# A change to a kernel

A Trainium2 kernel in raw Bass. Each change is traced through the code before it is run; then its result is given, and at the end why.

## The inputs

The reference program's inputs, by name, type and shape:

~~~text
x: float32 [3125, 256]
src: int32 [50000]
dst: int32 [50000]
edge_type_8: int32 [50000]
edge_weight: float32 [50000]
L0_gnn_weight: float32 [256, 256]
L0_gnn_bias: float32 [256]
L1_gnn_weight: float32 [8, 256, 256]
L1_gnn_bias: float32 [256]
~~~

## The kernel

This version passes the check below.

~~~python
import concourse.bass as bass
from concourse import mybir
from contextlib import ExitStack
def gnn_kernel(nc, x, src, dst, etype, ew, w0, b0, w1, b1, out):
    f32, i32 = mybir.dt.float32, mybir.dt.int32
    bf16, f16 = mybir.dt.bfloat16, mybir.dt.float16
    ALU = mybir.AluOpType
    ACT = mybir.ActivationFunctionType
    AX = mybir.AxisListType
    ds = bass.ds
    P = 128
    N, D = x.shape
    E = src.shape[0]
    R = w1.shape[0]
    KC = D // P
    NB = -(-N // P)
    NFULL = N // P
    NREST = N - NFULL * P
    NP = NB * P
    EP = 125
    EC = E // EP
    T = -(-E // P) + NB
    U = 16
    AHEAD = 8
    TI = T // U
    CI = EC // U
    assert EP * EC == E and TI * U == T and CI * U == EC and CI == NB and TI == CI + 1
    TU = 5
    assert NB % TU == 0 and D == KC * P and P == 128
    SR = 8
    G = 4
    FR = 4
    RF = 4
    NSF = (5, 2)
    EPS = 1e-5
    KEY_LOW = 16
    table0 = nc.dram_tensor("table0", [NP, D], f32, kind="Internal").ap()
    table1 = nc.dram_tensor("table1", [R * NP, D], f32, kind="Internal").ap()
    tables = (table0, table1)
    ctx = ExitStack()
    with ctx:
        def sb(name, shape, dt=f32):
            return ctx.enter_context(nc.sbuf_tensor(name, shape, dt))
        def sem(name):
            return ctx.enter_context(nc.semaphore(name))
        iota_p = sb("iota_p", [P, P])
        iota_g16 = sb("iota_g16", [P, P, G], f16)
        iota_t16 = sb("iota_t16", [P, T], f16)
        part = sb("part", [P, 1])
        ident = sb("ident", [P, P])
        before = sb("before", [P, P])
        upto = sb("upto", [NB, NB])
        ones = sb("ones", [P, P])
        zeros16 = sb("zeros16", [P, T], bf16)
        bias0 = sb("bias0", [P, D])
        bias1 = sb("bias1", [P, D])
        w0_sb = sb("w0_sb", [P, KC, D])
        x_sb = sb("x_sb", [P, NB, D])
        x1_sb = sb("x1_sb", [P, NB, D])
        agg1 = x_sb
        st_sum = sb("st_sum", [P, NB])
        st_sq = sb("st_sq", [P, NB])
        st_mean = sb("st_mean", [P, NB])
        st_std = sb("st_std", [P, NB])
        rstd = sb("rstd", [P, NB])
        shift = sb("shift", [P, NB])
        bn6 = sb("bn6", [P, NB, 6])
        eps_t = sb("eps_t", [P, 1])
        h_ring = sb("h_ring", [P, TU, D])
        hT_ring = sb("hT_ring", [P, TU, KC, P])
        src_i = sb("src_i", [EP, EC], i32)
        dst_i = sb("dst_i", [EP, EC], i32)
        type_i = sb("type_i", [EP, EC], i32)
        ew_f = sb("ew_f", [EP, EC])
        ew16 = [sb(f"ew16_{i}", [EP, EC], bf16) for i in range(3)]
        tmp_i = sb("tmp_i", [EP, EC], i32)
        tmp_f = sb("tmp_f", [EP, EC])
        row_f = sb("row_f", [EP, EC])
        bucket = sb("bucket", [EP, EC], f16)
        key_lo = sb("key_lo", [EP, EC])
        hi16 = [sb(f"hi16_{i}", [EP, EC], f16) for i in range(2)]
        lo16 = [sb(f"lo16_{i}", [EP, EC], f16) for i in range(2)]
        pos_t = [sb(f"pos_t{i}", [EP, EC]) for i in range(2)]
        pos_p = [sb(f"pos_p{i}", [EP, EC], f16) for i in range(2)]
        mask_mem = sb("mask_mem", [P, NB * EC], bf16)
        mask = mask_mem[0:EP, :].rearrange("p (b c) -> p b c", b=NB)
        w1_sb = mask_mem[:, 0:2 * KC * R * D].bitcast(f32).rearrange("p (k r d) -> p k r d", k=KC, r=R)
        scan = sb("scan", [P, P * 80])
        scan3 = scan[0:EP, 0:NB * EC].rearrange("p (b c) -> p b c", b=NB)
        stage1 = scan[:, 0:TU * R * D].rearrange("p (u r d) -> p u r d", u=TU, r=R)
        row_tot = sb("row_tot", [EP, NB])
        tot_i = sb("tot_i", [P, NB], i32)
        tiles_f = sb("tiles_f", [P, NB])
        tile_end = sb("tile_end", [P, NB])
        offs = sb("offs", [P, NB])
        col_i = sb("col_i", [NB, 1], i32)
        col_f = sb("col_f", [NB, 1])
        col_end = sb("col_end", [NB, 1])
        ended = h_ring[0:NB, 1:TU, :].rearrange("p u d -> p (u d)")[:, 0:T]
        tile_off = [sb(f"tile_off{i}", [1, T], i32) for i in range(2)]
        oh_t = sb("oh_t", [EP, SR, T], bf16)
        oh_p = sb("oh_p", [EP, FR, P, G], f16)
        idx = [sb(f"idx{i}", [P, T], i32) for i in range(2)]
        local = [sb(f"local{i}", [P, T]) for i in range(2)]
        ew_s = sb("ew_s", [P, T])
        idx_ring = sb("idx_ring", [P, U], i32)
        rows = sb("rows", [P, U, D])
        oh_f = [sb(f"oh_f{k}", [EP, FR, P, G], f16)[:, :, :, :] for k in range(2)] + [
            rows[0:EP, 4 * k:4 * k + 4, :].bitcast(bf16).rearrange("p (r u) d -> p r (u d)", r=FR)
            .rearrange("p r (m g) -> p r m g", g=G) for k in range(3)]
        oh_m = sb("oh_m", [P, U, P])
        free0 = oh_m[:, :, :].rearrange("p u m -> p (u m)")
        scratch = (free0, scan)
        bank = [ctx.enter_context(nc.psum_tensor(f"bank{i}", [P, 512], f32)) for i in range(8)]
        def transposed(u):
            return bank[(0, 1, 2, 5, 6)[u]][:, 0:D].rearrange("p (k n) -> p k n", k=KC)
        def table_bank(g):
            return bank[3 + g % 2]
        RANK = bank[7]
        MSG0, MSGN = 2, 4
        G1 = R // 2
        assert G1 == 4
        s_const = sem("s_const")
        s_ident = sem("s_ident")
        s_edges = sem("s_edges")
        s_x = sem("s_x")
        s_w = sem("s_w")
        s_bias = sem("s_bias")
        s_dve = sem("s_dve")
        s_act = sem("s_act")
        s_mask = sem("s_mask")
        s_scan = sem("s_scan")
        s_rowtot = [sem(f"s_rowtot{i}") for i in range(2)]
        s_total = [sem(f"s_total{i}") for i in range(2)]
        s_colend = [sem(f"s_colend{i}") for i in range(2)]
        s_colcum = [sem(f"s_colcum{i}") for i in range(2)]
        s_ended = [sem(f"s_ended{i}") for i in range(2)]
        s_tilerow = [sem(f"s_tilerow{i}") for i in range(2)]
        s_ohp = sem("s_ohp")
        s_sortready = sem("s_sortready")
        s_sortfree = sem("s_sortfree")
        s_sorted = [sem(f"s_sorted{i}") for i in range(2)]
        s_decoded = [sem(f"s_decoded{i}") for i in range(2)]
        s_stats = [sem(f"s_stats{i}") for i in range(2)]
        s_std = [sem(f"s_std{i}") for i in range(2)]
        s_norm = [sem(f"s_norm{i}") for i in range(2)]
        s_h = [sem(f"s_h{i}") for i in range(2)]
        s_tp = [sem(f"s_tp{i}") for i in range(2)]
        s_hT = [sem(f"s_hT{i}") for i in range(2)]
        s_mm = [sem(f"s_mm{i}") for i in range(2)]
        s_staged = [sem(f"s_staged{i}") for i in range(2)]
        s_stored0 = sem("s_stored0")
        s_stored1 = [sem(f"s_stored1_{u}") for u in range(TU)]
        s_bankfree = [sem(f"s_bankfree{i}") for i in range(2)]
        s_agg = [sem(f"s_agg{i}") for i in range(2)]
        s_idx = sem("s_idx")
        s_gather = [sem(f"s_gather{u}") for u in range(U)]
        s_ohm = sem("s_ohm")
        s_ohw = sem("s_ohw")
        s_msg = sem("s_msg")
        s_acc = sem("s_acc")
        s_final = sem("s_final")
        s_out = sem("s_out")
        s_place = sem("s_place")
        block = ctx.enter_context(nc.Block())
        @block.sync
        def _(sp):
            def edges(a):
                return a.rearrange("(p c) -> p c", p=EP)
            sp.dma_start(dst_i[:, :], edges(dst)).then_inc(s_edges, 16)
            sp.dma_start(src_i[:, :], edges(src)).then_inc(s_edges, 16)
            sp.dma_start(type_i[:, :], edges(etype)).then_inc(s_edges, 16)
            sp.dma_start(ew_f[:, :], edges(ew)).then_inc(s_edges, 16)
            sp.wait_ge(s_const, 2)
            sp.dma_start(x_sb[0:NREST, NFULL, :], x[NFULL * P:N, :]).then_inc(s_x, 16)
            sp.dma_start(x_sb[:, 0:NFULL, :],
                         x[0:NFULL * P, :].rearrange("(b p) d -> p b d", p=P)).then_inc(s_x, 16)
            sp.dma_start(w0_sb[:, :, :], w0.rearrange("(k p) d -> p k d", p=P)).then_inc(s_w, 16)
            sp.dma_start(bias0[:, :], b0.partition_broadcast(P)).then_inc(s_bias, 16)
            sp.dma_start(bias1[:, :], b1.partition_broadcast(P)).then_inc(s_bias, 16)
            with sp.Fori(0, NB) as b:
                sp.wait_ge(s_staged[0], b + 1)
                sp.dma_start(table0[ds(b * P, P), :], x1_sb[:, ds(b, 1), :]).then_inc(s_stored0, 16)
            sp.wait_ge(s_place, 1)
            for k in range(KC):
                sp.dma_start(w1_sb[:, k, :, :],
                             w1[:, k * P:(k + 1) * P, :].rearrange("r p d -> p r d")).then_inc(s_w, 16)
            table1_rows = table1.rearrange("(r n) d -> n r d", r=R)
            with sp.Fori(0, NB // TU) as i:
                for u in range(TU):
                    sp.wait_ge(s_bankfree[1], i * (TU * G1) + (u + 1) * G1)
                    sp.dma_start(table1_rows[ds(i * (TU * P) + u * P, P), :, :],
                                 stage1[:, u, :, :]).then_inc(s_stored1[u], 16)
            sp.wait_ge(s_final, 1)
            sp.dma_start(out[0:NFULL * P, :].rearrange("(b p) d -> p b d", p=P),
                         x1_sb[:, 0:NFULL, :]).then_inc(s_out, 16)
            sp.dma_start(out[NFULL * P:N, :], x1_sb[0:NREST, NFULL, :]).then_inc(s_out, 16)
            sp.wait_ge(s_out, 32)
        @block.gpsimd
        def _(pool):
            allow = dict(allow_small_or_imprecise_dtypes=True)
            nc.gpsimd.iota(iota_p[:, :], pattern=[[1, P]], base=0, channel_multiplier=0, **allow)
            nc.gpsimd.iota(iota_g16[:, :, :], pattern=[[1, P], [0, G]], base=0, channel_multiplier=0, **allow)
            nc.gpsimd.iota(iota_t16[:, :], pattern=[[1, T]], base=0, channel_multiplier=0, **allow)
            nc.gpsimd.iota(part[:, :], pattern=[[0, 1]], base=0, channel_multiplier=1, **allow)
            nc.gpsimd.memset(zeros16[:, :], 0.0)
            nc.gpsimd.memset(eps_t[:, :], EPS)
            nc.gpsimd.memset(ones[:, :], 1.0).then_inc(s_const, 1)
            nc.gpsimd.memset(x_sb[:, NFULL, :], 0.0).then_inc(s_const, 1)
            for layer in range(2):
                if layer == 0:
                    pool.wait_ge(s_stored0, 16 * NB)
                else:
                    for u in range(TU):
                        pool.wait_ge(s_stored1[u], 16 * (NB // TU))
                with pool.Fori(0, TI) as i:
                    for u in range(U):
                        if u % RF == 0:
                            pool.wait_ge(s_idx, i * (U // RF) + (u // RF + layer * (T // RF) + 1))
                            pool.nop(nofuse=True)
                        pool.indirect_dma_start(
                            out=rows[:, u, :], out_offset=None, in_=tables[layer][:, :],
                            in_offset=bass.IndirectOffsetOnAxis(ap=idx_ring[:, u:u + 1], axis=0),
                        ).then_inc(s_gather[u], 16)
        @block.scalar
        def _(act):
            steps = [0]
            def step(ins):
                steps[0] += 1
                ins.then_inc(s_act, 1)
                act.wait_ge(s_act, steps[0])
            act.wait_ge(s_x, 32)
            act.wait_ge(s_const, 2)
            with act.Fori(0, NB) as b:
                nc.scalar.activation(x1_sb[:, ds(b, 1), :], x_sb[:, ds(b, 1), :], ACT.Identity, scale=-1.0 / D,
                                     accum_out=st_mean[:, ds(b, 1)]).then_inc(s_stats[0], 1)
            act.wait_ge(s_stats[0], NB)
            with act.Fori(0, NB) as b:
                nc.scalar.activation(x1_sb[:, ds(b, 1), :], x_sb[:, ds(b, 1), :], ACT.Square,
                                     bias=st_mean[:, ds(b, 1)],
                                     accum_out=st_sq[:, ds(b, 1)]).then_inc(s_stats[0], 1)
            act.wait_ge(s_stats[0], 2 * NB)
            nc.scalar.activation(st_std[:, :], st_sq[:, :], ACT.Sqrt, bias=eps_t[:, 0:1],
                                 scale=1.0 / D).then_inc(s_std[0], 1)
            act.wait_ge(s_norm[0], 1)
            with act.Fori(0, NB) as b:
                nc.scalar.activation(h_ring[:, 0, :], x_sb[:, ds(b, 1), :], ACT.Relu, bias=shift[:, ds(b, 1)],
                                     scale=rstd[:, ds(b, 1)]).then_inc(s_h[0], 1)
                act.wait_ge(s_tp[0], b + 1)
                nc.scalar.activation(hT_ring[:, 0, :, :], transposed(3), ACT.Copy).then_inc(s_hT[0], 1)
                act.wait_ge(s_mm[0], b + 1)
                nc.scalar.activation(x1_sb[:, ds(b, 1), :], bank[6][:, 0:D], ACT.Copy).then_inc(s_staged[0], 1)
            def refill(layer, u, t):
                nc.scalar.activation(idx_ring[:, u:u + RF], idx[layer][:, ds(t, RF)], ACT.Copy).then_inc(s_idx, 1)
            def feed(layer, i, last):
                for u in range(U):
                    if layer == 0 and not (last and u + AHEAD >= U):
                        if u % AHEAD == 0:
                            act.wait_ge(s_ohm, i * (U // AHEAD) + (u // AHEAD + 2))
                        scaled((u + AHEAD) % U, i * U + (u + AHEAD))
                    if u % RF == RF - 1 and not last:
                        act.wait_ge(s_msg, i * U + (u + 1 + layer * T))
                        refill(layer, u + 1 - RF, i * U + (u + 1 - RF + U))
            def scaled(u, t):
                nc.scalar.activation(oh_m[:, u, :], oh_m[:, u, :], ACT.Copy,
                                     scale=ew_s[:, ds(t, 1)]).then_inc(s_ohw, 1)
            for layer in range(2):
                if layer == 1:
                    act.wait_ge(s_stats[1], 1)
                    nc.scalar.activation(st_std[:, :], st_sq[:, :], ACT.Sqrt, bias=eps_t[:, 0:1],
                                         scale=1.0 / D).then_inc(s_std[1], 1)
                    act.wait_ge(s_norm[1], 1)
                    for u in range(TU):
                        nc.scalar.activation(h_ring[:, u, :], x1_sb[:, u, :], ACT.Relu, bias=shift[:, u:u + 1],
                                             scale=rstd[:, u:u + 1]).then_inc(s_h[1], 1)
                    def hidden_group(i, last):
                        for u in range(TU):
                            act.wait_ge(s_tp[1], i * TU + (u + 1))
                            if not isinstance(i, int) or i > 0:
                                act.wait_ge(s_mm[1], i * (TU * G1) + (u + 1 - TU) * G1)
                            nc.scalar.activation(hT_ring[:, u, :, :], transposed(u),
                                                 ACT.Copy).then_inc(s_hT[1], 1)
                            if not last:
                                b = i * TU + (u + TU)
                                nc.scalar.activation(h_ring[:, u, :], x1_sb[:, ds(b, 1), :], ACT.Relu,
                                                     bias=shift[:, ds(b, 1)],
                                                     scale=rstd[:, ds(b, 1)]).then_inc(s_h[1], 1)
                    hidden_group(0, False)
                    with act.Fori(1, NB // TU - 1) as i:
                        hidden_group(i, False)
                    hidden_group(NB // TU - 1, True)
                act.wait_ge(s_decoded[layer], 1)
                if layer == 1:
                    act.wait_ge(s_msg, T)
                for u in range(0, U, RF):
                    refill(layer, u, u)
                if layer == 0:
                    act.wait_ge(s_ohm, 1)
                    for u in range(AHEAD):
                        scaled(u, u)
                with act.Fori(0, TI - 1) as i:
                    feed(layer, i, False)
                feed(layer, TI - 1, True)
        @block.vector
        def _(dve):
            steps = [0]
            def step(ins):
                steps[0] += 1
                ins.then_inc(s_dve, 1)
                dve.wait_ge(s_dve, steps[0])
            V = nc.vector
            dve.sem_inc(s_acc, 1)
            dve.wait_ge(s_const, 1)
            V.tensor_scalar(before[:, :], iota_p[:, :], part[:, 0:1], None, ALU.is_gt)
            V.tensor_scalar(upto[:, :], iota_p[0:NB, 0:NB], part[0:NB, 0:1], None, ALU.is_ge)
            step(V.tensor_scalar(ident[:, :], iota_p[:, :], part[:, 0:1], None, ALU.is_equal))
            V.sem_inc(s_ident, 1)
            def keys(layer):
                key_hi = pos_t[layer]
                node, other = (dst_i, src_i) if layer == 0 else (src_i, dst_i)
                step(V.tensor_scalar(tmp_i[:, :], node[:, :], 7, None, ALU.logical_shift_right))
                step(V.tensor_copy(bucket[:, :], tmp_i[:, :]))
                step(V.tensor_scalar(tmp_i[:, :], node[:, :], P - 1, None, ALU.bitwise_and))
                step(V.tensor_copy(key_lo[:, :], tmp_i[:, :]))
                if layer == 0:
                    step(V.tensor_copy(row_f[:, :], other[:, :]))
                else:
                    step(V.tensor_copy(row_f[:, :], type_i[:, :]))
                    step(V.tensor_copy(tmp_f[:, :], other[:, :]))
                    step(V.scalar_tensor_tensor(row_f[:, :], row_f[:, :], float(NP), tmp_f[:, :],
                                                ALU.mult, ALU.add))
                step(V.tensor_copy(tmp_i[:, :], row_f[:, :]))
                step(V.tensor_scalar(tmp_i[:, :], tmp_i[:, :], 4, None, ALU.logical_shift_right))
                step(V.tensor_copy(key_hi[:, :], tmp_i[:, :]))
                step(V.scalar_tensor_tensor(tmp_f[:, :], key_hi[:, :], -float(KEY_LOW), row_f[:, :],
                                            ALU.mult, ALU.add))
                step(V.tensor_scalar(hi16[layer][:, :], key_hi[:, :], 1.0, None, ALU.add))
                step(V.scalar_tensor_tensor(lo16[layer][:, :], tmp_f[:, :], float(P), key_lo[:, :],
                                            ALU.mult, ALU.add))
            def masks(b):
                return V.tensor_scalar(mask[:, ds(b, 1), :], bucket[:, :], b_col(b), None, ALU.is_equal)
            def totals(layer):
                step(V.tensor_copy(row_tot[:, :], scan3[:, :, EC - 1]))
                V.sem_inc(s_rowtot[layer], 1)
                dve.wait_ge(s_total[layer], 1)
                step(V.tensor_scalar(tiles_f[:, :], RANK[:, 0:NB], float(P - 1), None, ALU.add))
                step(V.tensor_copy(tot_i[:, :], tiles_f[:, :]))
                step(V.tensor_scalar(tot_i[:, :], tot_i[:, :], 7, None, ALU.logical_shift_right))
                step(V.tensor_copy(tiles_f[:, :], tot_i[:, :]))
                step(V.tensor_tensor_scan(tile_end[:, :], tiles_f[:, :], tiles_f[:, :], 0.0,
                                          ALU.add, ALU.max))
                step(V.tensor_tensor(tile_end[:, :], tile_end[:, :], tiles_f[:, :], ALU.subtract))
                step(V.tensor_scalar(tile_end[:, :], tile_end[:, :], float(P), -1.0, ALU.mult, ALU.add))
                step(V.tensor_tensor(offs[0:EP, :], tile_end[0:EP, :], RANK[0:EP, 32:32 + NB], ALU.add))
                step(V.tensor_scalar(col_f[:, :], RANK[0:NB, 64:65], float(P - 1), None, ALU.add))
                step(V.tensor_copy(col_i[:, :], col_f[:, :]))
                step(V.tensor_scalar(col_i[:, :], col_i[:, :], 7, None, ALU.logical_shift_right))
                V.tensor_copy(col_f[:, :], col_i[:, :]).then_inc(s_colend[layer], 1)
                dve.wait_ge(s_colcum[layer], 1)
                step(V.tensor_copy(col_end[:, :], RANK[0:NB, 65:66]))
                V.tensor_scalar(ended, iota_t16[0:NB, :], col_end[:, 0:1], None,
                                ALU.is_ge).then_inc(s_ended[layer], 1)
                dve.wait_ge(s_tilerow[layer], 1)
                step(V.tensor_scalar(tile_off[layer][:, :], RANK[0:1, 0:T], float(NB - 1), float(D),
                                     ALU.min, ALU.mult))
            def place_block(b):
                return V.scalar_tensor_tensor(scan3[:, ds(b, 1), :], scan3[:, ds(b, 1), :], offs[0:EP, ds(b, 1)],
                                              mask[:, ds(b, 1), :], ALU.add, ALU.mult)
            def positions(layer):
                step(V.tensor_reduce(tmp_f[:, :], scan3.rearrange("p b c -> p c b"), AX.X, ALU.add))
                step(V.tensor_copy(tmp_i[:, :], tmp_f[:, :]))
                step(V.tensor_scalar(tmp_i[:, :], tmp_i[:, :], 7, None, ALU.logical_shift_right))
                step(V.tensor_copy(pos_t[layer][:, :], tmp_i[:, :]))
                step(V.scalar_tensor_tensor(pos_p[layer][:, :], pos_t[layer][:, :], -float(P), tmp_f[:, :],
                                            ALU.mult, ALU.add))
            b_tab = iota_p
            def b_col(b):
                return b_tab[0:EP, ds(b, 1)]
            def scan_block(b):
                m = mask[:, ds(b, 1), :].rearrange("p a c -> p (a c)")
                s = scan3[:, ds(b, 1), :].rearrange("p a c -> p (a c)")
                return V.tensor_tensor_scan(s, m, m, 0.0, ALU.add, ALU.max)
            def sort_fields(layer, i, u):
                c = i * U + u
                r = u // G % FR
                own = [EP, P, G]
                def cols(a):
                    return a[:, ds(c, G)].rearrange("p (m g) -> p m g", m=1).broadcast_to(own)
                V.tensor_tensor(oh_p[:, r, :, :], iota_g16[0:EP, :, :], cols(pos_p[layer]),
                                ALU.is_equal).then_inc(s_ohp, 1)
                dve.wait_ge(s_ohp, i * (U // G) + (u // G + 1 + layer * (EC // G)))
                for k, f in enumerate([hi16[layer], lo16[layer]] + (ew16 if layer == 0 else [])):
                    V.tensor_tensor(oh_f[k][:, r, :, :], oh_p[:, r, :, :], cols(f), ALU.mult)
            def sort_tile(layer, c, u, n1):
                dve.wait_ge(s_sortfree, n1)
                V.tensor_scalar(oh_t[:, u % SR, :], iota_t16[0:EP, :], pos_t[layer][:, ds(c, 1)], None,
                                ALU.is_equal).then_inc(s_sortready, 1)
            def decode(layer, bk):
                dve.wait_ge(s_sorted[layer], 1)
                dec_i, dec_j = (scratch[layer][:, k * T:(k + 1) * T].bitcast(i32) for k in (0, 1))
                dec_f, dec_g = (scratch[layer][:, k * T:(k + 1) * T] for k in (2, 3))
                step(V.tensor_copy(dec_i, bank[bk + 1][:, 0:T]))
                step(V.tensor_scalar(dec_j, dec_i, 7, None, ALU.logical_shift_right))
                step(V.tensor_copy(dec_f, dec_j))
                step(V.tensor_scalar(dec_j, dec_i, P - 1, None, ALU.bitwise_and))
                step(V.tensor_copy(local[layer][:, :], dec_j))
                step(V.scalar_tensor_tensor(dec_f, bank[bk][:, 0:T], float(KEY_LOW), dec_f,
                                            ALU.mult, ALU.add))
                step(V.tensor_scalar(dec_f, dec_f, -float(KEY_LOW), 0.0, ALU.add, ALU.max))
                step(V.tensor_scalar(dec_g, bank[bk][:, 0:T], 0.0, -2.0 * P, ALU.is_equal, ALU.mult))
                step(V.tensor_tensor(local[layer][:, :], local[layer][:, :], dec_g, ALU.add))
                if layer == 0:
                    step(V.tensor_copy(dec_g, bank[bk + 2][:, 0:T]))
                    step(V.tensor_tensor(dec_g, dec_g, bank[bk + 3][:, 0:T], ALU.add))
                    step(V.tensor_tensor(ew_s[:, :], dec_g, bank[bk + 4][:, 0:T], ALU.add))
                step(V.tensor_copy(idx[layer][:, :], dec_f))
                V.sem_inc(s_decoded[layer], 1)
            def one_hots(layer, t, u):
                own = [P, AHEAD, P]
                V.tensor_tensor(oh_m[:, u:u + AHEAD, :],
                                iota_p[:, :].rearrange("p (a m) -> p a m", a=1).broadcast_to(own),
                                local[layer][:, ds(t, AHEAD)].rearrange("p (a m) -> p a m", m=1).broadcast_to(own),
                                ALU.is_equal).then_inc(s_ohm, 1)
            dve.wait_ge(s_edges, 64)
            keys(0)
            step(V.tensor_copy(ew16[0][:, :], ew_f[:, :]))
            step(V.tensor_tensor(tmp_f[:, :], ew_f[:, :], ew16[0][:, :], ALU.subtract))
            step(V.tensor_copy(ew16[1][:, :], tmp_f[:, :]))
            step(V.tensor_tensor(ew16[2][:, :], tmp_f[:, :], ew16[1][:, :], ALU.subtract))
            with dve.Fori(0, NB) as b:
                masks(b).then_inc(s_mask, 1)
            dve.wait_ge(s_mask, NB)
            with dve.Fori(0, NB) as b:
                scan_block(b).then_inc(s_scan, 1)
            dve.wait_ge(s_scan, NB)
            totals(0)
            with dve.Fori(0, NB) as b:
                place_block(b).then_inc(s_scan, 1)
            dve.wait_ge(s_scan, 2 * NB)
            positions(0)
            dve.wait_ge(s_std[0], 1)
            step(V.reciprocal(rstd[:, :], st_std[:, :]))
            step(V.tensor_tensor(shift[:, :], st_mean[:, :], rstd[:, :], ALU.mult))
            V.sem_inc(s_norm[0], 1)
            keys(1)
            with dve.Fori(0, CI) as i:
                for u in range(U):
                    if u % G == 0:
                        sort_fields(0, i, u)
                    sort_tile(0, i * U + u, u, i * U + (u + 1))
                masks(i).then_inc(s_mask, 1)
                dve.wait_ge(s_mask, i + (NB + 1))
                scan_block(i).then_inc(s_scan, 1)
            dve.wait_ge(s_scan, 3 * NB)
            decode(0, 0)
            dve.wait_ge(s_x, 32)
            dve.wait_ge(s_bias, 32)
            dve.wait_ge(s_stored0, 16 * NB)
            V.tensor_tensor(x1_sb[:, :, :], x_sb[:, :, :],
                            bias0[:, :].rearrange("p (b d) -> p b d", b=1).broadcast_to([P, NB, D]), ALU.add)
            one_hots(0, 0, 0)
            totals(1)
            with dve.Fori(0, NB) as b:
                place_block(b).then_inc(s_scan, 1)
            dve.wait_ge(s_scan, 4 * NB)
            V.sem_inc(s_place, 1)
            positions(1)
            def accumulate(layer, t, u, n):
                acc = (x1_sb if layer == 0 else agg1)[:, :, :].rearrange("p b d -> p (b d)")
                off = dve.value_load(tile_off[layer][0:1, ds(t, 1)], min_val=0, max_val=(NB - 1) * D)
                dve.wait_ge(s_msg, n + 1)
                dve.wait_ge(s_acc, n + 1)
                V.tensor_tensor(acc[:, ds(off, D)], acc[:, ds(off, D)], bank[MSG0 + u % MSGN][:, 0:D],
                                ALU.add).then_inc(s_acc, 1)
            def message_group(layer, i, last, sort):
                for u in range(U):
                    t = i * U + u
                    n = i * U + (u + layer * T)
                    if sort and u % G == 0:
                        sort_fields(1, i, u)
                    if sort:
                        sort_tile(1, t, u, n + (EC + 1))
                    if u % AHEAD == 0 and not (last and u + AHEAD == U):
                        one_hots(layer, i * U + (u + AHEAD), (u + AHEAD) % U)
                    accumulate(layer, t, u, n)
            with dve.Fori(0, CI) as i:
                message_group(0, i, False, True)
            decode(1, 0)
            message_group(0, TI - 1, True, False)
            dve.wait_ge(s_acc, T + 1)
            with dve.Fori(0, NB) as b:
                V.bn_stats(bn6[:, ds(b, 1), :], x1_sb[:, ds(b, 1), :]).then_inc(s_agg[0], 1)
            dve.wait_ge(s_agg[0], NB)
            step(V.tensor_tensor(st_mean[:, :], bn6[:, :, 1], bn6[:, :, 4], ALU.add))
            step(V.tensor_tensor(st_sum[:, :], bn6[:, :, 1], bn6[:, :, 4], ALU.subtract))
            step(V.tensor_tensor(st_sum[:, :], st_sum[:, :], st_sum[:, :], ALU.mult))
            step(V.tensor_tensor(st_sq[:, :], bn6[:, :, 2], bn6[:, :, 5], ALU.add))
            step(V.scalar_tensor_tensor(st_sq[:, :], st_sum[:, :], D / 4.0, st_sq[:, :], ALU.mult, ALU.add))
            V.sem_inc(s_stats[1], 1)
            dve.wait_ge(s_std[1], 1)
            step(V.reciprocal(rstd[:, :], st_std[:, :]))
            step(V.scalar_tensor_tensor(shift[:, :], st_mean[:, :], -0.5, rstd[:, :], ALU.mult, ALU.mult))
            V.sem_inc(s_norm[1], 1)
            def stage_group(i, first):
                for u in range(TU):
                    if not first:
                        dve.wait_ge(s_stored1[u], i * 16)
                    for g in range(G1):
                        dve.wait_ge(s_mm[1], i * (TU * G1) + (u * G1 + g + 1))
                        last = V.tensor_copy(stage1[:, u, 2 * g:2 * g + 2, :].rearrange("p r d -> p (r d)"),
                                             table_bank(g)[:, :])
                        last.then_inc(s_bankfree[1], 1)
            V.tensor_copy(agg1[:, :, :],
                          bias1[:, :].rearrange("p (b d) -> p b d", b=1).broadcast_to([P, NB, D]))
            stage_group(0, True)
            with dve.Fori(1, NB // TU) as i:
                stage_group(i, False)
            one_hots(1, 0, 0)
            with dve.Fori(0, TI - 1) as i:
                message_group(1, i, False, False)
            message_group(1, TI - 1, True, False)
            dve.wait_ge(s_acc, 2 * T + 1)
            V.scalar_tensor_tensor(x1_sb[:, :, :], agg1[:, :, :], 0.0, x1_sb[:, :, :],
                                   ALU.max, ALU.add).then_inc(s_final, 1)
        @block.tensor
        def _(pe):
            TE = nc.tensor
            pe.sem_inc(s_sortfree, SR)
            def rank_products(layer):
                if layer == 0:
                    pe.wait_ge(s_const, 1)
                    pe.wait_ge(s_ident, 1)
                pe.wait_ge(s_rowtot[layer], 1)
                kw = dict(start=True, stop=True)
                TE.matmul(RANK[:, 0:NB], ones[0:EP, :], row_tot[:, :], **kw)
                TE.matmul(RANK[:, 32:32 + NB], before[0:EP, :], row_tot[:, :], **kw)
                TE.matmul(RANK[0:NB, 64:65], row_tot[:, :], ones[0:EP, 0:1], **kw).then_inc(s_total[layer], 1)
                pe.wait_ge(s_colend[layer], 1)
                TE.matmul(RANK[0:NB, 65:66], upto[:, :], col_f[:, :], **kw).then_inc(s_colcum[layer], 1)
                pe.wait_ge(s_ended[layer], 1)
                TE.matmul(RANK[0:1, 0:T], ones[0:NB, 0:1], ended, **kw).then_inc(s_tilerow[layer], 1)
            def transposes(i, u, first):
                pe.wait_ge(s_h[1], i * TU + (u + 1))
                if not first:
                    pe.wait_ge(s_hT[1], i * TU + (u + 1 - TU))
                for k in range(KC):
                    last = TE.transpose(transposed(u)[:, k, :], h_ring[:, u, k * P:(k + 1) * P], ident[:, :])
                last.then_inc(s_tp[1], 1)
            def table_rows(i, u, first):
                pe.wait_ge(s_hT[1], i * TU + (u + 1))
                for g in range(G1):
                    if not (first and u == 0 and g < 2):
                        pe.wait_ge(s_bankfree[1], i * (TU * G1) + (u * G1 + g + 1 - 2))
                    for k in range(KC):
                        last = TE.matmul(table_bank(g)[:, :], hT_ring[:, u, k, :],
                                         w1_sb[:, k, 2 * g:2 * g + 2, :].rearrange("p r d -> p (r d)"),
                                         start=(k == 0), stop=(k == KC - 1))
                    last.then_inc(s_mm[1], 1)
            def table():
                pe.wait_ge(s_w, 16 * (1 + KC))
                for u in range(TU):
                    transposes(0, u, True)
                for u in range(TU):
                    table_rows(0, u, True)
                    transposes(1, u, False)
                with pe.Fori(1, NB // TU - 1) as i:
                    for u in range(TU):
                        table_rows(i, u, False)
                        transposes(i + 1, u, False)
                for u in range(TU):
                    table_rows(NB // TU - 1, u, False)
            def sort_edges(layer, kind):
                for k in range(NSF[layer]):
                    last = TE.matmul(bank[k][:, 0:T], zeros16[0:EP, 0:P], zeros16[0:EP, :],
                                     start=(kind == "open"), stop=(kind == "close"))
                if kind == "close":
                    last.then_inc(s_sorted[layer], 1)
            def sort_tile(layer, u, n1):
                pe.wait_ge(s_sortready, n1)
                for k in range(NSF[layer]):
                    last = TE.matmul(bank[k][:, 0:T], oh_f[k][:, u // G % FR, :, u % G], oh_t[:, u % SR, :],
                                     start=False, stop=False)
                last.then_inc(s_sortfree, 1)
            def message(layer, i, u, first):
                n1 = i * U + (u + 1 + layer * T)
                if layer == 0:
                    pe.wait_ge(s_ohw, n1)
                else:
                    pe.wait_ge(s_ohm, i * (U // AHEAD) + (u // AHEAD + 1 + T // AHEAD))
                pe.wait_ge(s_gather[u], i * 16 + 16 * (1 + layer * TI))
                if not (first and u < MSGN and layer == 0):
                    pe.wait_ge(s_acc, i * U + (u + 2 - MSGN + layer * T))
                TE.matmul(bank[MSG0 + u % MSGN][:, 0:D], oh_m[:, u, :], rows[:, u, :],
                          start=True, stop=True).then_inc(s_msg, 1)
            rank_products(0)
            pe.wait_ge(s_w, 16)
            sort_edges(0, "open")
            with pe.Fori(0, CI) as i:
                for u in range(U):
                    sort_tile(0, u, i * U + (u + 1))
                    if u == 4:
                        pe.wait_ge(s_h[0], i + 1)
                        for k in range(KC):
                            last = TE.transpose(transposed(3)[:, k, :], h_ring[:, 0, k * P:(k + 1) * P],
                                                ident[:, :])
                        last.then_inc(s_tp[0], 1)
                    if u == 10:
                        pe.wait_ge(s_hT[0], i + 1)
                        for k in range(KC):
                            last = TE.matmul(bank[6][:, 0:D], hT_ring[:, 0, k, :], w0_sb[:, k, :],
                                             start=(k == 0), stop=(k == KC - 1))
                        last.then_inc(s_mm[0], 1)
            sort_edges(0, "close")
            rank_products(1)
            pe.wait_ge(s_decoded[0], 1)
            sort_edges(1, "open")
            def group(layer, i, first, sort):
                for u in range(U):
                    message(layer, i, u, first)
                    if sort:
                        sort_tile(1, u, i * U + (EC + u + 1))
            group(0, 0, True, True)
            with pe.Fori(1, CI) as i:
                group(0, i, False, True)
            sort_edges(1, "close")
            group(0, TI - 1, False, False)
            table()
            group(1, 0, True, False)
            with pe.Fori(1, TI) as i:
                group(1, i, False, False)
_INS = ['x', 'src', 'dst', 'edge_type_8', 'edge_weight', 'L0_gnn_weight', 'L0_gnn_bias', 'L1_gnn_weight', 'L1_gnn_bias']
_OUTS = [((3125, 256), 'float32')]
def kernel(**inputs):
    import numpy as _np
    import concourse.bacc as _bacc
    from concourse import mybir as _mybir
    from concourse.bass_utils import run_bass_kernel_spmd as _run
    nc = _bacc.Bacc("TRN2", target_bir_lowering=False, num_devices=1)
    arrays, args = {}, []
    for name in _INS:
        a = _np.ascontiguousarray(inputs[name])
        arrays[f"in_{name}_dram"] = a
        args.append(nc.dram_tensor(f"in_{name}_dram", a.shape, _mybir.dt.from_np(a.dtype), kind="ExternalInput").ap())
    for i, (shape, dtype) in enumerate(_OUTS):
        dt = _mybir.dt.from_np(_np.dtype(dtype))
        args.append(nc.dram_tensor(f"out_{i}_dram", shape, dt, kind="ExternalOutput").ap())
    gnn_kernel(nc, *args)
    r = _run(nc, [arrays], core_ids=[0])
    return r.results[0]["out_0_dram"]
~~~

## The check

Each version is built for the chip and then run in the instruction-level simulator with its race detector on. The run must end, and the outputs must be finite and agree with the reference within bounds. A version can fail by a data race, a semaphore race, a deadlock, NaN or inf, wrong values, a read of memory that it has not written, or a refusal by the build. The simulator fills memory that was never written with NaN and refuses most reads of bytes that still belong to an earlier tile.

## Change 1, to the kernel above

~~~diff
--- before.py
+++ after.py
@@ -29,7 +29,11 @@
     assert NB % TU == 0 and D == KC * P and P == 128
     SR = 8
     G = 4
-    FR = 4
+    EC0 = EC // 2
+    U0 = EC0 // NB
+    assert U0 * NB == EC0 and U0 == 2 * G
+    LAG = 4
+    FR = 2
     RF = 4
     NSF = (5, 2)
     EPS = 1e-5
@@ -37,6 +41,7 @@
     table0 = nc.dram_tensor("table0", [NP, D], f32, kind="Internal").ap()
     table1 = nc.dram_tensor("table1", [R * NP, D], f32, kind="Internal").ap()
     tables = (table0, table1)
+    scattered = nc.dram_tensor("scattered", [P * T, 2], f32, kind="Internal").ap()
     ctx = ExitStack()
     with ctx:
         def sb(name, shape, dt=f32):
@@ -106,8 +111,14 @@
         idx_ring = sb("idx_ring", [P, U], i32)
         rows = sb("rows", [P, U, D])
         oh_f = [sb(f"oh_f{k}", [EP, FR, P, G], f16)[:, :, :, :] for k in range(2)] + [
-            rows[0:EP, 4 * k:4 * k + 4, :].bitcast(bf16).rearrange("p (r u) d -> p r (u d)", r=FR)
+            rows[0:EP, 2 * k:2 * k + 2, :].bitcast(bf16).rearrange("p (r u) d -> p r (u d)", r=FR)
             .rearrange("p r (m g) -> p r m g", g=G) for k in range(3)]
+        back = rows[:, 8:12, :].rearrange("p u d -> p (u d)")[:, 0:2 * T].rearrange("p (t k) -> p t k", k=2)
+        spare = hT_ring[0:EP, 1:TU, :, :].rearrange("p u k m -> p (u k m)")
+        pay = spare[:, 0:2 * EC0].rearrange("p (c k) -> p c k", k=2)
+        place = spare[:, 2 * EC0:3 * EC0].bitcast(i32)
+        pay_ring = sb("pay_ring", [EP, U0, 2])
+        place_ring = sb("place_ring", [EP, U0], i32)
         oh_m = sb("oh_m", [P, U, P])
         free0 = oh_m[:, :, :].rearrange("p u m -> p (u m)")
         scratch = (free0, scan)
@@ -117,7 +128,9 @@
         def table_bank(g):
             return bank[3 + g % 2]
         RANK = bank[7]
-        MSG0, MSGN = 2, 4
+        def message_bank(u):
+            return bank[2 + u // 2 % 4][:, u % 2 * D:(u % 2 + 1) * D]
+        RING = 8
         G1 = R // 2
         assert G1 == 4
         s_const = sem("s_const")
@@ -162,6 +175,12 @@
         s_final = sem("s_final")
         s_out = sem("s_out")
         s_place = sem("s_place")
+        s_zero = sem("s_zero")
+        s_zeroed = sem("s_zeroed")
+        s_pay = sem("s_pay")
+        s_payring = sem("s_payring")
+        s_scat = [sem(f"s_scat{u}") for u in range(U0)]
+        s_back = sem("s_back")
         block = ctx.enter_context(nc.Block())
         @block.sync
         def _(sp):
@@ -171,6 +190,10 @@
             sp.dma_start(src_i[:, :], edges(src)).then_inc(s_edges, 16)
             sp.dma_start(type_i[:, :], edges(etype)).then_inc(s_edges, 16)
             sp.dma_start(ew_f[:, :], edges(ew)).then_inc(s_edges, 16)
+            sp.wait_ge(s_zero, 1)
+            sp.dma_start(scattered.rearrange("(p a t) k -> p a (t k)", p=P, a=4),
+                         zeros16[:, :].bitcast(f32).rearrange("p (a t) -> p a t", a=1)
+                         .broadcast_to([P, 4, T // 2])).then_inc(s_zeroed, 16)
             sp.wait_ge(s_const, 2)
             sp.dma_start(x_sb[0:NREST, NFULL, :], x[NFULL * P:N, :]).then_inc(s_x, 16)
             sp.dma_start(x_sb[:, 0:NFULL, :],
@@ -181,6 +204,9 @@
             with sp.Fori(0, NB) as b:
                 sp.wait_ge(s_staged[0], b + 1)
                 sp.dma_start(table0[ds(b * P, P), :], x1_sb[:, ds(b, 1), :]).then_inc(s_stored0, 16)
+            for u in range(U0):
+                sp.wait_ge(s_scat[u], 16 * NB)
+            sp.dma_start(back, scattered.rearrange("(p t) k -> p t k", p=P)).then_inc(s_back, 16)
             sp.wait_ge(s_place, 1)
             for k in range(KC):
                 sp.dma_start(w1_sb[:, k, :, :],
@@ -203,10 +229,30 @@
             nc.gpsimd.iota(iota_g16[:, :, :], pattern=[[1, P], [0, G]], base=0, channel_multiplier=0, **allow)
             nc.gpsimd.iota(iota_t16[:, :], pattern=[[1, T]], base=0, channel_multiplier=0, **allow)
             nc.gpsimd.iota(part[:, :], pattern=[[0, 1]], base=0, channel_multiplier=1, **allow)
-            nc.gpsimd.memset(zeros16[:, :], 0.0)
+            nc.gpsimd.memset(zeros16[:, :], 0.0).then_inc(s_zero, 1)
             nc.gpsimd.memset(eps_t[:, :], EPS)
             nc.gpsimd.memset(ones[:, :], 1.0).then_inc(s_const, 1)
             nc.gpsimd.memset(x_sb[:, NFULL, :], 0.0).then_inc(s_const, 1)
+            def scatter_columns(i, first):
+                for u in range(U0):
+                    if u % G == 0:
+                        if not first:
+                            for v in range(u, u + G):
+                                pool.wait_ge(s_scat[v], i * 16)
+                        nc.gpsimd.tensor_copy(pay_ring[:, u:u + G, :], pay[:, ds(i * U0 + u, G), :])
+                        nc.gpsimd.tensor_copy(place_ring[:, u:u + G],
+                                              place[:, ds(i * U0 + u, G)]).then_inc(s_payring, 1)
+                        pool.wait_ge(s_payring, i * (U0 // G) + (u // G + 1))
+                        pool.nop(nofuse=True)
+                    pool.indirect_dma_start(
+                        out=scattered[:, :],
+                        out_offset=bass.IndirectOffsetOnAxis(ap=place_ring[:, u:u + 1], axis=0),
+                        in_=pay_ring[:, u, :], in_offset=None).then_inc(s_scat[u], 16)
+            pool.wait_ge(s_zeroed, 16)
+            pool.wait_ge(s_pay, 1)
+            scatter_columns(0, True)
+            with pool.Fori(1, NB) as i:
+                scatter_columns(i, False)
             for layer in range(2):
                 if layer == 0:
                     pool.wait_ge(s_stored0, 16 * NB)
@@ -381,14 +427,15 @@
                 s = scan3[:, ds(b, 1), :].rearrange("p a c -> p (a c)")
                 return V.tensor_tensor_scan(s, m, m, 0.0, ALU.add, ALU.max)
             def sort_fields(layer, i, u):
-                c = i * U + u
+                c = i * (U if layer else U0) + u
                 r = u // G % FR
+                dve.wait_ge(s_sortfree, c + (SR - G + layer * EC0))
                 own = [EP, P, G]
                 def cols(a):
                     return a[:, ds(c, G)].rearrange("p (m g) -> p m g", m=1).broadcast_to(own)
                 V.tensor_tensor(oh_p[:, r, :, :], iota_g16[0:EP, :, :], cols(pos_p[layer]),
                                 ALU.is_equal).then_inc(s_ohp, 1)
-                dve.wait_ge(s_ohp, i * (U // G) + (u // G + 1 + layer * (EC // G)))
+                dve.wait_ge(s_ohp, i * ((U if layer else U0) // G) + (u // G + 1 + layer * (EC0 // G)))
                 for k, f in enumerate([hi16[layer], lo16[layer]] + (ew16 if layer == 0 else [])):
                     V.tensor_tensor(oh_f[k][:, r, :, :], oh_p[:, r, :, :], cols(f), ALU.mult)
             def sort_tile(layer, c, u, n1):
@@ -399,21 +446,25 @@
                 dve.wait_ge(s_sorted[layer], 1)
                 dec_i, dec_j = (scratch[layer][:, k * T:(k + 1) * T].bitcast(i32) for k in (0, 1))
                 dec_f, dec_g = (scratch[layer][:, k * T:(k + 1) * T] for k in (2, 3))
-                step(V.tensor_copy(dec_i, bank[bk + 1][:, 0:T]))
+                step(V.tensor_copy(dec_g, bank[bk][:, 0:T]))
+                step(V.scalar_tensor_tensor(dec_f, dec_g, float(KEY_LOW * P), bank[bk + 1][:, 0:T],
+                                            ALU.mult, ALU.add))
+                if layer == 0:
+                    dve.wait_ge(s_back, 16)
+                    step(V.tensor_tensor(dec_f, dec_f, back[:, :, 0], ALU.add))
+                step(V.tensor_copy(dec_i, dec_f))
                 step(V.tensor_scalar(dec_j, dec_i, 7, None, ALU.logical_shift_right))
-                step(V.tensor_copy(dec_f, dec_j))
+                step(V.tensor_copy(dec_g, dec_j))
+                step(V.tensor_scalar(idx[layer][:, :], dec_g, -float(KEY_LOW), 0.0, ALU.add, ALU.max))
                 step(V.tensor_scalar(dec_j, dec_i, P - 1, None, ALU.bitwise_and))
                 step(V.tensor_copy(local[layer][:, :], dec_j))
-                step(V.scalar_tensor_tensor(dec_f, bank[bk][:, 0:T], float(KEY_LOW), dec_f,
-                                            ALU.mult, ALU.add))
-                step(V.tensor_scalar(dec_f, dec_f, -float(KEY_LOW), 0.0, ALU.add, ALU.max))
-                step(V.tensor_scalar(dec_g, bank[bk][:, 0:T], 0.0, -2.0 * P, ALU.is_equal, ALU.mult))
+                step(V.tensor_scalar(dec_g, dec_f, 0.0, -2.0 * P, ALU.is_equal, ALU.mult))
                 step(V.tensor_tensor(local[layer][:, :], local[layer][:, :], dec_g, ALU.add))
                 if layer == 0:
                     step(V.tensor_copy(dec_g, bank[bk + 2][:, 0:T]))
                     step(V.tensor_tensor(dec_g, dec_g, bank[bk + 3][:, 0:T], ALU.add))
-                    step(V.tensor_tensor(ew_s[:, :], dec_g, bank[bk + 4][:, 0:T], ALU.add))
-                step(V.tensor_copy(idx[layer][:, :], dec_f))
+                    step(V.tensor_tensor(dec_g, dec_g, bank[bk + 4][:, 0:T], ALU.add))
+                    step(V.tensor_tensor(ew_s[:, :], dec_g, back[:, :, 1], ALU.add))
                 V.sem_inc(s_decoded[layer], 1)
             def one_hots(layer, t, u):
                 own = [P, AHEAD, P]
@@ -438,19 +489,31 @@
                 place_block(b).then_inc(s_scan, 1)
             dve.wait_ge(s_scan, 2 * NB)
             positions(0)
+            own = slice(EC0, EC)
+            step(V.scalar_tensor_tensor(pay[:, :, 0], hi16[0][:, own], float(KEY_LOW * P), lo16[0][:, own],
+                                        ALU.mult, ALU.add))
+            step(V.tensor_copy(pay[:, :, 1], ew_f[:, own]))
+            step(V.scalar_tensor_tensor(place, pos_p[0][:, own], float(T), pos_t[0][:, own], ALU.mult, ALU.add))
+            V.sem_inc(s_pay, 1)
+            def sort_group(i):
+                for u in range(U0):
+                    if u % G == 0:
+                        sort_fields(0, i, u)
+                    sort_tile(0, i * U0 + u, u, i * U0 + (u + 1))
+            def rank_group(i):
+                masks(i).then_inc(s_mask, 1)
+                dve.wait_ge(s_mask, i + (NB + 1))
+                scan_block(i).then_inc(s_scan, 1)
             dve.wait_ge(s_std[0], 1)
             step(V.reciprocal(rstd[:, :], st_std[:, :]))
             step(V.tensor_tensor(shift[:, :], st_mean[:, :], rstd[:, :], ALU.mult))
             V.sem_inc(s_norm[0], 1)
+            sort_group(0)
             keys(1)
-            with dve.Fori(0, CI) as i:
-                for u in range(U):
-                    if u % G == 0:
-                        sort_fields(0, i, u)
-                    sort_tile(0, i * U + u, u, i * U + (u + 1))
-                masks(i).then_inc(s_mask, 1)
-                dve.wait_ge(s_mask, i + (NB + 1))
-                scan_block(i).then_inc(s_scan, 1)
+            rank_group(0)
+            with dve.Fori(1, NB) as i:
+                sort_group(i)
+                rank_group(i)
             dve.wait_ge(s_scan, 3 * NB)
             decode(0, 0)
             dve.wait_ge(s_x, 32)
@@ -468,25 +531,28 @@
             def accumulate(layer, t, u, n):
                 acc = (x1_sb if layer == 0 else agg1)[:, :, :].rearrange("p b d -> p (b d)")
                 off = dve.value_load(tile_off[layer][0:1, ds(t, 1)], min_val=0, max_val=(NB - 1) * D)
-                dve.wait_ge(s_msg, n + 1)
+                if u % 2 == 0:
+                    dve.wait_ge(s_msg, n + 2)
                 dve.wait_ge(s_acc, n + 1)
-                V.tensor_tensor(acc[:, ds(off, D)], acc[:, ds(off, D)], bank[MSG0 + u % MSGN][:, 0:D],
-                                ALU.add).then_inc(s_acc, 1)
-            def message_group(layer, i, last, sort):
+                V.tensor_tensor(acc[:, ds(off, D)], acc[:, ds(off, D)], message_bank(u), ALU.add).then_inc(s_acc, 1)
+            def message_group(layer, i, first, last, sort):
                 for u in range(U):
-                    t = i * U + u
-                    n = i * U + (u + layer * T)
                     if sort and u % G == 0:
                         sort_fields(1, i, u)
                     if sort:
-                        sort_tile(1, t, u, n + (EC + 1))
-                    if u % AHEAD == 0 and not (last and u + AHEAD == U):
-                        one_hots(layer, i * U + (u + AHEAD), (u + AHEAD) % U)
-                    accumulate(layer, t, u, n)
-            with dve.Fori(0, CI) as i:
-                message_group(0, i, False, True)
+                        sort_tile(1, i * U + u, u, i * U + (u + EC0 + 1))
+                    if u % AHEAD == LAG and not (last and u + AHEAD > U):
+                        one_hots(layer, i * U + (u + AHEAD - LAG), (u + AHEAD - LAG) % U)
+                    if u >= LAG or not first:
+                        accumulate(layer, i * U + (u - LAG), (u - LAG) % U, i * U + (u - LAG + layer * T))
+                if last:
+                    for u in range(U - LAG, U):
+                        accumulate(layer, i * U + u, u, i * U + (u + layer * T))
+            message_group(0, 0, True, False, True)
+            with dve.Fori(1, CI) as i:
+                message_group(0, i, False, False, True)
             decode(1, 0)
-            message_group(0, TI - 1, True, False)
+            message_group(0, TI - 1, False, True, False)
             dve.wait_ge(s_acc, T + 1)
             with dve.Fori(0, NB) as b:
                 V.bn_stats(bn6[:, ds(b, 1), :], x1_sb[:, ds(b, 1), :]).then_inc(s_agg[0], 1)
@@ -516,9 +582,10 @@
             with dve.Fori(1, NB // TU) as i:
                 stage_group(i, False)
             one_hots(1, 0, 0)
-            with dve.Fori(0, TI - 1) as i:
-                message_group(1, i, False, False)
-            message_group(1, TI - 1, True, False)
+            message_group(1, 0, True, False, False)
+            with dve.Fori(1, TI - 1) as i:
+                message_group(1, i, False, False, False)
+            message_group(1, TI - 1, False, True, False)
             dve.wait_ge(s_acc, 2 * T + 1)
             V.scalar_tensor_tensor(x1_sb[:, :, :], agg1[:, :, :], 0.0, x1_sb[:, :, :],
                                    ALU.max, ALU.add).then_inc(s_final, 1)
@@ -588,23 +655,23 @@
                 else:
                     pe.wait_ge(s_ohm, i * (U // AHEAD) + (u // AHEAD + 1 + T // AHEAD))
                 pe.wait_ge(s_gather[u], i * 16 + 16 * (1 + layer * TI))
-                if not (first and u < MSGN and layer == 0):
-                    pe.wait_ge(s_acc, i * U + (u + 2 - MSGN + layer * T))
-                TE.matmul(bank[MSG0 + u % MSGN][:, 0:D], oh_m[:, u, :], rows[:, u, :],
+                if u % 2 == 0 and not (first and u < RING and layer == 0):
+                    pe.wait_ge(s_acc, i * U + (u + 3 - RING + layer * T))
+                TE.matmul(message_bank(u), oh_m[:, u, :], rows[:, u, :],
                           start=True, stop=True).then_inc(s_msg, 1)
             rank_products(0)
             pe.wait_ge(s_w, 16)
             sort_edges(0, "open")
-            with pe.Fori(0, CI) as i:
-                for u in range(U):
-                    sort_tile(0, u, i * U + (u + 1))
-                    if u == 4:
+            with pe.Fori(0, NB) as i:
+                for u in range(U0):
+                    sort_tile(0, u, i * U0 + (u + 1))
+                    if u == 1:
                         pe.wait_ge(s_h[0], i + 1)
                         for k in range(KC):
                             last = TE.transpose(transposed(3)[:, k, :], h_ring[:, 0, k * P:(k + 1) * P],
                                                 ident[:, :])
                         last.then_inc(s_tp[0], 1)
-                    if u == 10:
+                    if u == 5:
                         pe.wait_ge(s_hT[0], i + 1)
                         for k in range(KC):
                             last = TE.matmul(bank[6][:, 0:D], hT_ring[:, 0, k, :], w0_sb[:, k, :],
@@ -618,7 +685,7 @@
                 for u in range(U):
                     message(layer, i, u, first)
                     if sort:
-                        sort_tile(1, u, i * U + (EC + u + 1))
+                        sort_tile(1, u, i * U + (EC0 + u + 1))
             group(0, 0, True, True)
             with pe.Fori(1, CI) as i:
                 group(0, i, False, True)
~~~

### Trace

1. Hunks in diff order.
- Constants: EC0, U0, LAG are new, and FR goes from 4 to 2.
- DRAM `scattered` [P*T, 2] is new.
- `oh_f[2..4]` move to rows slots 0 to 5; `back` views rows 8:12; `pay`/`place` view hT_ring 1:TU; `pay_ring` and `place_ring` are new.
- `message_bank` puts two messages in each of banks 2 to 5, with RING 8.
- Semaphores s_zero, s_zeroed, s_pay, s_payring, s_scat[8], s_back.
- sync: a zeroing DMA, and a read-back DMA after table0.
- gpsimd: `scatter_columns`.
- vector: a new s_sortfree wait in `sort_fields`, `decode` rewritten, payload computed, `keys(1)` moved, accumulates delayed by LAG.
- tensor: layer 0 loop of NB x U0, and pairwise s_acc waits.

2. Sizes. N=3125 and D=256 give NB=25. CI=NB gives EC=400, so E=50000, T=391+25=416 and TI=26. EC0=200 and U0=8=2*G, so the asserts hold. oh_p and two oh_f shrink from 4096 to 2048 bytes each per partition, while the rings add 96 bytes, so space falls.

3. Views. `rows[0:EP, 2k:2k+2]` as bf16 is [125,2,512], which becomes [125,2,128,4], equal to oh_p. k=0..2 occupies slots 0 to 5. `back` takes 832 of the 1024 floats in slots 8 to 11, so it is disjoint from them. `spare` has 4*2*128=1024 floats; pay takes 0:400 and place 400:600. Layer 0 hidden work uses only hT_ring slot 0.

4. Zeroing. The destination "(p a t) k" has t=104, giving [128,4,208]. zeros16 is 416 bf16, or 208 floats, broadcast over 4, so the shapes agree and every row is written. sync waits for `s_zero`, incremented on the zeros16 memset. Scatters wait for `s_zeroed` 16. These DMAs are not ordered by queue, but this full completion count orders zeros before scatters.

5. Payload. hi16 is key_hi+1, at most 196 in layer 0, so pay 0 is at most 196*2048+2047, exact in fp32. place = pos_p*416+pos_t matches the "(p t) k" read-back, and its maximum 53247 is in bounds. Each write is followed by a `step` wait before `V.sem_inc(s_pay, 1)`.

6. Scatter ring. Trip 0 does not wait. Trip 1 waits for s_scat[0..3] at 16 before overwriting slots 0..3, and for [4..7] before 4..7; trip 24 waits for 384. s_payring waits run 1, 2, then 3, 4, up to 50. Could the pay_ring copy be unfinished when only the place_ring copy signals? Both copies split partitions alike, and by the Trainium skill's GPSIMD page each core finishes its share of one instruction before the next, with the signal needing all cores. Neither copy reads another core's partitions.

7. Do unfinished scatters race with each other in `scattered`? Sorted positions are distinct, so rows within and across DMAs are distinct. The Trainium skill wants unique indices within one DMA, which holds. A detector that charged a scatter with the whole tensor would object; the printed lines do not decide that. sync waits for all eight s_scat at 400 before reading back.

8. sort_fields reuse. Column c overwrites the r used by c-8..c-5, needing c-4 tiles done: s_sortfree = 8+c-4 = c+4, which is `SR - G`. At c=0 the initial 8 passes. Layer 1, c=0 waits for 204: 196 layer 0 tiles done, covering 192..195 in r=0. Layer 1, c=396 waits for 600, 392 layer 1 tiles, as needed. s_ohp totals 50 in layer 0, matching EC0//G. sort_tile's n1, c+201 in layer 1, frees oh_t from eight tiles back.

9. Layer 0 loop. PE at u=1 waits for s_h, which needs s_norm[0], incremented before `sort_group(0)`. At u=5 it waits for s_hT, which needs only the transposes at u=1. DVE at c=8 needs four tiles, and PE can run all eight issued. `keys(1)` now follows group 0 but precedes `rank_group(0)`, the first reader of the new bucket; it does not touch layer 0's hi16, lo16 or positions. s_mask and s_scan counts still reach 2*NB and 3*NB.

10. decode. dec_f = (hi+1)*2048+lo, plus `back`. Shift by 7 gives 16*(hi+1)+low4; subtracting 16 gives the row. Layer 1's maximum is about 3.3 million, below 2^24. Empty slots give 0, so idx clamps to 0 and local becomes -256. Each instruction has one PSUM input, as the Trainium skill requires of VectorE. `s_back` 16 precedes the reads, and gathers into rows 8..11 follow s_decoded through refill and s_idx.

11. Does waiting on s_back create a cycle? s_back needs table0 stores (PE and ACT) and scatters (s_pay, already given). sync's s_place wait comes after the read-back. The chain is acyclic.

12. Message banks. Message n needs accumulates n-8 and n-7 done: count n-6 plus the initial 1 is n-5, equal to `u + 3 - RING`. At n=8 it waits for 3. DVE at even u waits for s_msg n+2, so it never reads a bank while the second half is being written. The second start=True clears bits, not data, and each message is one matmul, so the first half survives. Layer 1 first waits for 411, covering 408 and 409.

13. one_hots reuse. At u=4 slots 8..15 are rewritten after accumulates through i*16-1, whose pair wait proves those messages done. At u=12 slots 0..7 follow accumulate 7, s_msg at least i*16+8. Count is 1+25*2+1=52=T/8. The last u=12 is skipped because 20>16.

14. Deadlock trial in layer 0 messages. DVE u=8 needs four layer 1 tiles, hence messages 0..3, whose one-hots exist and are scaled. u=12 needs messages 0..7, also scaled initially. ACT's s_ohm 2 comes at u=4. DVE u=0 of trip 1 needs tile 11; message 10 needs s_acc 5, with twelve accumulates already issued. After trip 24, 396 accumulates are issued; message 398 needs 393, so the sort closes and decode(1) proceeds. The last group accumulates through 415, giving s_acc 417.

15. Negative offset `i*16-4` occurs only for i>=1, so the smallest dynamic index is 12. Stale hT_ring payload is overwritten only after s_norm[1], far behind s_back.

16. Every count examined closes. The riskiest new access is the many unordered indirect writes into `scattered`, closed by distinct positions, `s_zeroed` before and the `s_scat` waits before read-back. The forecast is a pass, with the detector's view of those writes as the residual risk.

Verdict before the run: it passes the check (chance of passing: 77 in 100).

### Result

The version passed the check.

## Why change 1 passed

A near version failed with a data race:

~~~text
RaceCondition: Single-core race (core 0)
WRITE(oh_m) without proper synchronization with prior op READ(oh_m) which is PE instruction #1135, but this WRITE is only synchronized with PE instructions through #1134.
Prior Instruction I-3700 :  PE Matmult wait:S[s_gather4]>=16 out=[dt.float32@bank4_set:[[512, 128], [1, 256]]] in=[dt.float32@rows_set+1024:[[4096, 128], [1, 256]], dt.float32@oh_m_set+512:[[2048, 128], [1, 128]]] start_tensor_calc=True stop_tensor_calc=True tile_size=(128, 128) tile_position=(0, 0)  update:S[s_msg]++1
[cut]
~~~

From that version to this one:

~~~diff
--- before.py
+++ after.py
@@ -542,6 +542,6 @@
                     if sort:
                         sort_tile(1, i * U + u, u, i * U + (u + EC0 + 1))
-                    if u % AHEAD == 0 and not (last and u + AHEAD == U):
-                        one_hots(layer, i * U + (u + AHEAD), (u + AHEAD) % U)
+                    if u % AHEAD == LAG and not (last and u + AHEAD > U):
+                        one_hots(layer, i * U + (u + AHEAD - LAG), (u + AHEAD - LAG) % U)
                     if u >= LAG or not first:
                         accumulate(layer, i * U + (u - LAG), (u - LAG) % U, i * U + (u - LAG + layer * T))
~~~

The easiest place to break is the rewrite of `oh_m`. `one_hots` overwrites eight slots on the vector engine, and its proof that the earlier matmuls have read them is the `s_msg` wait inside earlier `accumulate` calls, joined in the trips that also sort by the new `s_sortfree` wait of `sort_fields`. The `accumulate` calls now run LAG = 4 tiles late.

In this version, `u % AHEAD == LAG` puts the rewrite of slots 0..7 at u = 12. Accumulate 7 has been issued by then, and accumulate 6 waited for `s_msg` 8, so messages 0..7 are complete. At u = 4 of a later trip, accumulates through i*16-1 precede the rewrite of slots 8..15.

The near version rewrote slots 0..7 at u = 8, when only accumulates 0..3 had been issued and `s_msg` was proven to 4. `sort_fields` at u = 8 waits for `s_sortfree` 212, which also covers only messages 0..3. The message names exactly the next one: `s_gather4`, `oh_m_set+512` (slot 4 of 128 floats) and bank4, which is `message_bank(4)`. PE #1134 is likely the last matmul of sort tile 3.

The rule comes from the code and the message: an overwrite by another engine needs a wait covering its last reader. Before change 1, accumulate 7 preceded the u = 8 rewrite and had waited for `s_msg` 8.

The trace in hindsight. The forecast was right. Step 13 decided it: "u=12 slots 0..7 follow accumulate 7, s_msg at least i*16+8" is the ordering that the near version lacked, and the u = 4 case and the count 1+25*2+1 = 52 also recount correctly.



Step 16 ranked the unordered scatters as riskiest, whereas the near run broke at the `oh_m` rewrite. The pass settles step 7's open doubt: the detector did not object to the indirect writes into `scattered`. That settles nothing about the chip; step 7's argument there rests on distinct sorted positions.

To carry over. When a consumer loop is delayed by some tiles, find every buffer rewrite that relied on the consumer's waits, and recount which reads are proven complete at its new place. Here the rewrite moved by the same four tiles.
